# A change to a kernel

A Trainium2 kernel in raw Bass for eight cores. Each change is traced through the code before it is run; then its result is given, and at the end why.

## The inputs

From the reference program:

~~~python
kernel_name = 'mk_cond_resid_d2_seqx_r8_51d876'
~~~

The reference program's inputs, by name, type and shape, before any split over the cores:

~~~text
x: float32 [8, 128, 256]
cond_2048: float32 [8, 256]
L0_cond_Wq: float32 [128, 128]
L0_cond_Wo: float32 [128, 128]
L1_cond_ada_w: float32 [256, 1536]
L1_cond_ada_b: float32 [1536]
L1_cond_qkv_w: float32 [256, 6144]
L1_cond_qkv_b: float32 [6144]
L1_cond_out_w: float32 [2048, 256]
L1_cond_out_b: float32 [256]
L1_cond_ffn_w1: float32 [256, 1024]
L1_cond_ffn_b1: float32 [1024]
L1_cond_ffn_w2: float32 [1024, 256]
L1_cond_ffn_b2: float32 [256]
~~~

## The kernel

This version passes the check below. Parts that the changes do not touch are left out, as marked.

~~~python
from contextlib import ExitStack
import concourse.bass as bass
from concourse import mybir
F32 = mybir.dt.float32
F32R = mybir.dt.float32r
ALU = mybir.AluOpType
ACT = mybir.ActivationFunctionType
AX = mybir.AxisListType
P = 128
CORES = 8
T = 256
D = 128
NH0, DK = 8, 16
NH1, DH = 16, 128
DIM, INNER, MLP = T, NH1 * DH, 4 * T
KT = DIM // P
NEG = 1e30
LN_EPS = 1e-6
HEAD_ROWS = 32
MASK_ROW = DK
MAX_ROW = DK + 1
TILES = 2
TILE_HEADS = NH0 // TILES
HALF_SCALE1 = float(DH) ** -0.25
ROW = 32
ROWS = P // ROW
PAIRS = NH1 // 2
HPG = 4
GROUPS = NH1 // HPG
MB = MLP // P
AT = 4
V_STEPS = (0, 3, 5)
SPLIT_MB = MB - 2
FIRST_BUSY, LN_BUSY = 6, (4, 3)
X_IN, W_REP, ROLES = 0, T, T + TILES * P
FRONT = ROLES + 3
MASK, TEMB, ADA_B, QKV_B, B1 = 0, T, T + 2, T + 14, T + 62
TABLE = T + 70
def row_roles():
    import numpy as np
    t = np.zeros((P, 3), np.float32)
    for j in range(TILE_HEADS):
        o = j * HEAD_ROWS
        t[o:o + DK, 0] = DK ** -0.5
        t[o + MASK_ROW] = NEG, -NEG, 1.0
        t[o + MAX_ROW, 1] = 1.0
    return t
def build_program(nc, front, table, rows, wo_t, ada_w, w_qk, w_v, w_out, w_1, w_2, out):
    ctx = ExitStack()
    with ctx:
        def sb(name, shape, dt=F32):
            return ctx.enter_context(nc.sbuf_tensor(name, shape, dt))
        semaphores = {}
        def s(name):
            if name not in semaphores:
                semaphores[name] = ctx.enter_context(nc.semaphore("s_" + name))
            return semaphores[name]
        head = sb("head", [P, FRONT])
        x_in = head[:, X_IN:X_IN + T]
# ... lines 60 to 67 left out
        ident = sb("ident", [P, P])
        ada = sb("ada", [P, 3, KT, 2 * DIM])
        temb_wide = sb("temb_wide", [P, KT, ROW])
        mod_rows = sb("mod_rows", [P, 2, P])
        gate_rows = sb("gate_rows", [P, 2, P])
        mod = sb("mod", [P, 8])
# ... lines 74 to 77 left out
        moments = sb("moments", [P, 2, 2])
        deviation = sb("deviation", [P, 2])
        rstd = sb("rstd", [P, 2])
# ... lines 81 to 83 left out
        left = sb("left", [P, TILES, T])
        right = sb("right", [P, TILES, T])
        left_max = sb("left_max", [P, TILES, T])
        max_cols = sb("max_cols", [P, TILES, 2, P])
# ... lines 88 to 91 left out
        exp0 = sb("exp0", [P, NH0, 2, T])
        w1 = exp0[:, 0:4, :, :].rearrange("p h k t -> p (h k t)").rearrange("p (k n) -> p k n", k=KT)
        w2 = exp0[:, 4:8, :, :].rearrange("p h k t -> p (h k t)").rearrange("p (m n) -> p m n", m=MB)
        wqk = sb("wqk", [P, PAIRS, KT, 4, DH])
# ... lines 96 to 105 left out
        x2 = sb("x2", [P, DIM])
        warm = sb("warm", [P, 4])
        xn = sb("xn", [P, DIM])
        x1 = sb("x1", [P, KT, D])
        x2_t = sb("x2_t", [P, KT, D])
        result = sb("result", [P, DIM])
        prob = sb("prob", [P, 2, 2, D])
        prob_t = sb("prob_t", [P, 2, 2 * D])
        at = sb("at", [P, AT, 2, D])
        x_gate = sb("x_gate", [P, DIM])
        x_base = sb("x_base", [P, DIM])
        hidden = sb("hidden", [P, MB, D])
        hidden_h = sb("hidden_h", [P, MB, D], F32R)
        hidden_l = sb("hidden_l", [P, MB, D], F32R)
        banks = [ctx.enter_context(nc.psum_tensor(f"bank{i}", [P, 512], F32)) for i in range(8)]
        bank_z, bank_values, bank_warm = banks[4:6], banks[6], banks[7]
        bank_sums, bank_context, bank_out0 = (banks[0], banks[4]), (banks[1], banks[5]), banks[6]
        bank_rows, bank_mod, bank_gates = (banks[0], banks[3], banks[0]), (banks[1], banks[5]), [banks[i] for i in (3, 4, 5, 7)]
        bank_x1 = banks[4:6]
        bank_qk = banks[0:2]
        bank_v = banks[2]
        bank_s = banks[3:5]
        bank_t, bank_o = (banks[5], banks[0]), banks[7]
        bank_a = [banks[6]] * (PAIRS - 2) + [banks[1], banks[2]]
        bank_x2 = banks[3:5]
        bank_h = [banks[i] for i in (0, 1, 2, 5)]
        bank_f = banks[6]
        def three(pe, dst, ah, al, bh, bl, start, stop):
            pe.matmul(dst, al, bh, start=start, stop=False)
            pe.matmul(dst, ah, bl, start=False, stop=False)
            return pe.matmul(dst, ah, bh, start=False, stop=stop)
        def ln_moments(dve, l, src, ready, count):
            dve.wait_ge(ready, count)
            dve.bn_stats(stats[:, l, :], src).then_inc(s(f"ln_sums{l}"), 1)
            dve.wait_ge(s(f"ln_sums{l}"), 1)
            dve.bn_aggr(moments[:, l, :], stats[:, l, :]).then_inc(s(f"ln_moments{l}"), 1)
        def ln_deviation(act, l):
            if l == 0:
                act.wait_ge(s("epsilon"), 1)
            act.wait_ge(s(f"ln_moments{l}"), 1)
            act.activation(deviation[:, l:l + 1], moments[:, l, 1:2], ACT.Sqrt, bias=epsilon[:, :]).then_inc(s(f"ln_deviation{l}"), 1)
        def ln_normal(dve, l, src):
            dve.wait_ge(s(f"ln_deviation{l}"), 1)
            dve.reciprocal(rstd[:, l:l + 1], deviation[:, l:l + 1]).then_inc(s(f"ln_rstd{l}"), 1)
            dve.wait_ge(s(f"ln_rstd{l}"), 1)
            dve.tensor_scalar(xn[:, :], src, moments[:, l, 0:1], rstd[:, l:l + 1],
                              ALU.subtract, ALU.mult).then_inc(s(f"ln_normal{l}"), 1)
        def ln_turn(pe, l, bank):
            pe.wait_ge(s(f"ln_normal{l}"), 1)
            for k in range(KT):
                pe.transpose(bank[k][:, 0:P], xn[:, k * P:(k + 1) * P], ident[:, :]).then_inc(s(f"ln_turned{l}"), 1)
        def ln_modulate_act(act, l, bank, dst):
            act.wait_ge(s("modulation"), l + 1)
            act.wait_ge(s(f"ln_turned{l}"), 1)
            act.activation(dst[:, 0, :], bank[0][:, 0:P], ACT.Identity, bias=mod[:, 4 * l:4 * l + 1],
                           scale=mod[:, 4 * l + 2:4 * l + 3]).then_inc(s(f"ln_modulated{l}"), 1)
        def ln_modulate_dve(dve, l, bank, dst):
            dve.wait_ge(s("modulation"), l + 1)
            dve.wait_ge(s(f"ln_turned{l}"), 2)
            dve.tensor_scalar(dst[:, 1, :], bank[1][:, 0:P], mod[:, 4 * l + 3:4 * l + 4], mod[:, 4 * l + 1:4 * l + 2],
                              ALU.mult, ALU.add).then_inc(s(f"ln_modulated{l}"), 1)
        blk = ctx.enter_context(nc.Block())
        @blk.sync
        def _(sp):
            def load_ada(part):
                sp.dma_start(ada[:, part, :, :].rearrange("p k n -> p (k n)"), ada_w[part]).then_inc(s(f"ld_ada{part}"), 16)
            def load_qk(p):
                sp.dma_start(wqk[:, p, :, :, :].rearrange("p k w n -> p (k w n)"), w_qk[p])\
                  .then_inc(s(f"ld_qk{p}"), 16)
            def load_chunk(what, g):
                dst = (wv if what == "v" else wo)[:, g, :, :].rearrange("p a n -> p (a n)")
                sp.dma_start(dst, (w_v if what == "v" else w_out)[g]).then_inc(s(f"ld_{what}{g}"), 16)
            sp.dma_start(head[:, :], front).then_inc(s("ld_front"), 16)
            sp.dma_start(tab[:, :], table).then_inc(s("ld_table"), 16)
            sp.wait_ge(s("ld_front"), 16)
            load_ada(0)
            sp.dma_start(w_o[:, :, :, :], wo_t).then_inc(s("ld_w_o"), 16)
            load_qk(0)
            load_ada(1)
            load_qk(1)
            load_chunk("v", 0)
            sp.dma_start(row_b[:, :, :].rearrange("p a n -> p (a n)"), rows).then_inc(s("ld_rows"), 16)
            load_chunk("o", 0)
            load_qk(2)
            load_chunk("v", 1)
            load_qk(3)
            load_chunk("o", 1)
            load_qk(4)
            load_chunk("v", 2)
            load_ada(2)
            sp.wait_ge(s("weighed"), 2)
            sp.wait_ge(s("qk_biased"), 2)
            sp.dma_start(w2.rearrange("p m n -> p (m n)"), w_2).then_inc(s("ld_w2"), 16)
            sp.wait_ge(s("qk_biased"), 3)
            load_qk(5)
            load_chunk("o", 2)
            sp.wait_ge(s("qk_biased"), 4)
            load_qk(6)
            load_chunk("v", 3)
            sp.wait_ge(s("qk_biased"), 5)
            load_qk(7)
            load_chunk("o", 3)
            sp.wait_ge(s("qk_biased"), 6)
            sp.dma_start(w1.rearrange("p k n -> p (k n)"), w_1).then_inc(s("ld_w1"), 16)
            sp.wait_ge(s("result"), 1)
            sp.dma_start(out, result[:, :]).then_inc(s("stored"), 16)
            sp.wait_ge(s("stored"), 16)
        @blk.gpsimd
        def _(pool):
            pool.memset(ident[:, :], 0.0).then_inc(s("zeroed"), 1)
            pool.memset(ones_c[:, :, :], 0.0).then_inc(s("zeroed"), 1)
            pool.wait_ge(s("zeroed"), 2)
            pool.affine_select(out=ident[:, :], in_=ident[:, :], compare_op=ALU.not_equal, fill=1.0, base=0,
                               pattern=[[-1, P]], channel_multiplier=1).then_inc(s("constants"), 1)
            for a in range(2):
                pool.memset(ones_c[:, a, 16 * a:16 * a + 16], 1.0).then_inc(s("constants"), 1)
            pool.memset(max_cols[:, :, :, :], 0.0).then_inc(s("max_columns_zeroed"), 1)
            pool.memset(v_cols[:, :, :, :, :], 0.0).then_inc(s("value_columns_zeroed"), 1)
            pool.memset(epsilon[:, :], LN_EPS).then_inc(s("epsilon"), 1)
            pool.wait_ge(s("ld_table"), 16)
            for l in range(2):
                last = pool.tensor_scalar(mod_b[:, 4 * l:4 * l + 4], tab[:, ADA_B + 6 * l:ADA_B + 6 * l + 4], 1.0, 0.0,
                                          ALU.mult, ALU.add)
            last.then_inc(s("mod_b_copied"), 1)
            pool.wait_ge(s("mod_b_copied"), 1)
            scales = mod_b[:, :].rearrange("p (l i) -> p l i", l=2)[:, :, 2:4]
            pool.tensor_scalar(scales, scales, 1.0, None, ALU.add).then_inc(s("mod_b"), 1)
            pool.tensor_scalar(temb_wide[:, :, :], temb[:, :].unsqueeze(2).to_broadcast([P, KT, ROW]), 1.0, None, ALU.mult)\
                .then_inc(s("temb_wide"), 1)
            pool.tensor_scalar(qk_b[:, :].rearrange("p (h w) -> p w h", w=2),
                               qkv_b[:, 0:2 * NH1].rearrange("p (w h) -> p w h", w=2), HALF_SCALE1, None, ALU.mult)                .then_inc(s("qk_bias"), 1)
            pool.wait_ge(s("ln_modulated0"), KT)
            pool.wait_ge(s("rows_read"), 2)
            pool.tensor_tensor(gate_rows[:, 1, :], gate_rows[:, 0, :], row_b[:, 1, :], ALU.mult).then_inc(s("gate_bias_rows"), 1)
            pool.wait_ge(s("gates"), ROWS)
            for g in range(GROUPS):
                pool.wait_ge(s(f"ld_o{g}"), 16)
                pool.tensor_tensor(wo[:, g, :, :], wo[:, g, :, :],
                                   gate_bc[:, 0, :].unsqueeze(1).to_broadcast([P, HPG, DIM]), ALU.mult)\
                    .then_inc(s("weights_gated"), 1)
            for i in range(SPLIT_MB // 2):
                two = slice(2 * i, 2 * i + 2)
                pool.wait_ge(s("w2_gated"), i + 1)
                pool.tensor_scalar(w2_h[:, two, :], w2[:, two, :], 1.0, 0.0, ALU.mult, ALU.add).then_inc(s("w2_high"), 1)
                pool.wait_ge(s("w2_high"), i + 1)
                pool.tensor_tensor(w2_l[:, two, :], w2[:, two, :], w2_h[:, two, :].bitcast(F32), ALU.subtract)\
                    .then_inc(s("w2_split"), 1)
            pool.wait_ge(s("ln_modulated1"), KT)
            pool.tensor_tensor(x_base[:, :], x_base[:, :], x2[:, :], ALU.add).then_inc(s("x_base"), 1)
        @blk.tensor
        def _(pe):
            def keep_busy(n, bank):
                for _ in range(n):
                    pe.matmul(bank[:, 0:P], ones, ones, start=True, stop=True)
            def queries(g):
                if g == 0:
                    pe.wait_ge(s("ld_front"), 16)
                pe.matmul(bank_z[g][:, 0:T], w_rep[:, g, :], x_in[:, :], start=True, stop=True).then_inc(s("queries"), 1)
            def values():
                for k in range(2):
                    mm = pe.matmul(bank_values[:, k * P:(k + 1) * P], x_in[:, k * P:(k + 1) * P], w_q,
                                   start=True, stop=True)
                mm.then_inc(s("values"), 1)
            def scores_qk(g):
                pe.wait_ge(s("right"), g + 1)
                for k in range(2):
                    for j in range(TILE_HEADS):
                        o = HEAD_ROWS * j
                        if g == 1 and k == 0 and j == 2:
                            pe.wait_ge(s("value_columns"), 1)
                        mm = pe.matmul(banks[TILE_HEADS * g + j][:, k * T:(k + 1) * T],
                                       left[o:o + MAX_ROW, g, k * P:(k + 1) * P], right[o:o + MAX_ROW, g, :],
                                       start=True, stop=True)
                        if k == 1:
                            mm.then_inc(s("scores_q"), 1)
            def max_rows(g):
                pe.wait_ge(s("row_max"), TILE_HEADS * (g + 1))
                if g == 0:
                    pe.wait_ge(s("constants"), 3)
                for k in range(2):
                    mm = pe.transpose(banks[TILE_HEADS * g][:, k * P:(k + 1) * P], max_cols[:, g, k, :], ident[:, :])
                mm.then_inc(s("max_rows"), 1)
            def scores_kq(g):
                pe.wait_ge(s("left_with_max"), g + 1)
                for k in range(2):
                    for j in range(TILE_HEADS):
                        o = HEAD_ROWS * j
                        mm = pe.matmul(banks[TILE_HEADS * g + j][:, k * T:(k + 1) * T],
                                       right[o:o + MAX_ROW + 1, g, k * P:(k + 1) * P],
                                       left_max[o:o + MAX_ROW + 1, g, :], start=True, stop=True)
                        if k == 1:
                            mm.then_inc(s("scores_k"), 1)
            def rows_of(part, last=True):
                if part == 0:
                    pe.wait_ge(s("temb_wide"), 1)
                pe.wait_ge(s(f"ld_ada{part}"), 16)
                for k in range(KT):
                    for j in range(ROWS):
                        mm = pe.matmul(bank_rows[part][ROW * j:ROW * (j + 1), 0:P], temb_wide[:, k, :],
                                       ada[:, part, k, j * P:(j + 1) * P], start=(k == 0), stop=(last and k == KT - 1))
                if last:
                    mm.then_inc(s("rows"), 1)
            def gate_rows_of():
                rows_of(1, last=False)
                pe.wait_ge(s("ld_rows"), 16)
                for j in range(ROWS):
                    mm = pe.matmul(bank_rows[1][ROW * j:ROW * (j + 1), 0:P], ones[ROW * j:ROW * j + 1, 0:ROW],
                                   row_b[ROW * j:ROW * j + 1, 0, :], start=False, stop=True)
                mm.then_inc(s("rows"), 1)
            def turn_modulation(l):
                pe.wait_ge(s("rows_read"), 1 if l == 0 else 3)
                pe.transpose(bank_mod[l][:, 0:P], mod_rows[:, l, :], ident[:, :]).then_inc(s("modulation_turned"), 1)
            def spread():
                pe.wait_ge(s("rows_read"), 2)
                pe.wait_ge(s("gate_bias_rows"), 1)
                for a in range(2):
                    for j in range(ROWS):
                        mm = pe.matmul(bank_gates[j][:, a * P:(a + 1) * P], ones[ROW * j:ROW * j + 1, :],
                                       gate_rows[ROW * j:ROW * j + 1, a, :], start=True, stop=True)
                mm.then_inc(s("spread"), 1)
            def weigh(bank, a, k, columns):
                for half in range(2):
                    for j in range(4):
                        h = 4 * a + j
                        mm = pe.matmul(bank[32 * j:32 * j + 32, 0:P], columns(k, h, half),
                                       exp0[:, h, k, half * P:(half + 1) * P],
                                       start=(k == 0 and half == 0), stop=(k == 1 and half == 1))
                return mm
            def sums(a):
                pe.wait_ge(s("exps"), TILE_HEADS * (a + 1))
                for k in range(2):
                    mm = weigh(bank_sums[a], a, k, lambda k, h, half: ones_c[:, half, :])
                mm.then_inc(s("summed"), 1)
            def context(a):
                for k in range(2):
                    mm = weigh(bank_context[a], a, k, lambda k, h, half: v_cols[:, k, h, half, :])
                mm.then_inc(s("weighed"), 1)
            def add_input():
                pe.wait_ge(s("exps"), NH0 - 1)
                pe.matmul(bank_out0[:, 0:T], ident[:, :], x_in[:, :], start=True, stop=False)
            def project(a):
                pe.wait_ge(s("normalised"), a + 1)
                if a == 0:
                    pe.wait_ge(s("ld_w_o"), 16)
                for half in range(2):
                    mm = pe.matmul(bank_out0[:, half * P:(half + 1) * P], w_o[:, a, half, :], context0[:, a, :],
                                   start=False, stop=(a == 1 and half == 1))
                mm.then_inc(s("projected"), 1)
            def busy_after(h, bank):
                pe.wait_ge(s("row_max"), h)
                keep_busy(2, bank)
            keep_busy(FIRST_BUSY, bank_warm)
            for g in range(TILES):
                queries(g)
            values()
            keep_busy(1, bank_warm)
            scores_qk(0)
            scores_qk(1)
            for h in range(TILE_HEADS - 1):
                busy_after(h + 1, banks[h])
            max_rows(0)
            keep_busy(2, banks[1])
            scores_kq(0)
            for h in range(TILE_HEADS + 1, NH0 - 1):
                busy_after(h + 1, banks[h])
            max_rows(1)
            keep_busy(2, banks[5])
            scores_kq(1)
            sums(0)
            context(0)
            add_input()
            sums(1)
            context(1)
            project(0)
            project(1)
            rows_of(0)
            gate_rows_of()
            turn_modulation(0)
            keep_busy(2, bank_warm)
            ln_turn(pe, 0, bank_x1)
            keep_busy(2, bank_warm)
            def project_qk(p):
                pe.wait_ge(s(f"ld_qk{p}"), 16)
                if p >= 2:
                    pe.wait_ge(s("qk_biased"), p - 1)
                for w in range(4):
                    for k in range(KT):
                        mm = pe.matmul(bank_qk[p % 2][:, w * D:(w + 1) * D], wqk[:, p, k, w, :], x1[:, k, :],
                                       start=(k == 0), stop=(k == KT - 1))
                mm.then_inc(s("qk_products"), 1)
            def project_v(g):
                pe.wait_ge(s(f"ld_v{g}"), 16)
                if g:
                    pe.wait_ge(s("v_read"), g)
                for k in range(KT):
                    mm = pe.matmul(bank_v[:, :], x1[:, k, :], wv[:, g, k, :], start=(k == 0), stop=(k == KT - 1))
                mm.then_inc(s("v_products"), 1)
            def scores(p):
                if p >= 2:
                    pe.wait_ge(s("exps1"), p - 1)
                pe.wait_ge(s("qk_biased"), p + 1)
                if p == 0:
                    pe.wait_ge(s("residuals"), ROWS)
                for a in range(2):
                    mm = pe.matmul(bank_s[p % 2][:, a * D:(a + 1) * D], qk[:, p % 2, 2 * a, :], qk[:, p % 2, 2 * a + 1, :],
                                   start=True, stop=True)
                mm.then_inc(s("scores"), 1)
            def turn(p):
                pe.wait_ge(s("probs"), p + 1)
                if 1 <= p < PAIRS - 1:
                    pe.wait_ge(s("probs_t"), p)
                for a in range(2):
                    mm = pe.transpose(bank_t[p // (PAIRS - 1)][:, a * D:(a + 1) * D], prob[:, p % 2, a, :], ident[:, :])
                mm.then_inc(s("probs_turned"), 1)
            def attend(p):
                pe.wait_ge(s("probs_t"), p + 1)
                pe.wait_ge(s("v_read"), p // 2 + 1)
                if p == 0:
                    pe.wait_ge(s("layer0_kept"), 1)
                if 0 < p < PAIRS - 2:
                    pe.wait_ge(s("attention"), p)
                for a in range(2):
                    j = 2 * (p % 2) + a
                    mm = pe.matmul(bank_a[p][:, a * D:(a + 1) * D], v_sb[:, (p // 2) % 2, j * DH:(j + 1) * DH],
                                   prob_t[:, p % 2, a * D:(a + 1) * D], start=True, stop=True)
                mm.then_inc(s("attended"), 1)
            def out_project(p):
                pe.wait_ge(s("attention"), p + 1)
                if p % 2 == 0:
                    pe.wait_ge(s("weights_gated"), p // 2 + 1)
                for a in range(2):
                    mm = pe.matmul(bank_o[:, 0:DIM], at[:, p % AT, a, :], wo[:, p // 2, 2 * (p % 2) + a, :],
                                   start=(p == 0 and a == 0), stop=(p == PAIRS - 1 and a == 1))
                mm.then_inc(s("out_products"), 1)
            pe.wait_ge(s("ln_modulated0"), KT)
            project_qk(0)
            project_qk(1)
            spread()
            project_v(0)
            scores(0)
            scores(1)
            for p in range(PAIRS - 2):
                project_qk(p + 2)
                turn(p)
                if p in V_STEPS:
# ... lines 451 to 463 left out
            out_project(PAIRS - 1)
            rows_of(2)
            turn_modulation(1)
            keep_busy(LN_BUSY[0], bank_h[1])
            ln_turn(pe, 1, bank_x2)
            keep_busy(LN_BUSY[1], bank_h[1])
            def ffn_in(m):
                if m == 0:
                    pe.wait_ge(s("ln_modulated1"), KT)
                    pe.wait_ge(s("ld_w1"), 16)
                if m >= len(bank_h):
                    pe.wait_ge(s("hidden"), m - len(bank_h) + 1)
                for k in range(KT):
                    mm = pe.matmul(bank_h[m % len(bank_h)][:, 0:D], w1[:, k, m * P:(m + 1) * P], x2_t[:, k, :],
                                   start=(k == 0), stop=(k == KT - 1))
                mm.then_inc(s("hidden_products"), 1)
            def ffn_out(m):
                start, stop = m == 0, m == MB - 1
                if m < SPLIT_MB:
                    pe.wait_ge(s("w2_split"), m // 2 + 1)
                    pe.wait_ge(s("hidden_low"), m + 1)
                    three(pe, bank_f[:, 0:DIM], hidden_h[:, m, :], hidden_l[:, m, :], w2_h[:, m, :], w2_l[:, m, :],
                          start, stop)
                else:
                    pe.wait_ge(s("w2_gated"), m // 2 + 1)
                    pe.wait_ge(s("hidden"), m + 1)
                    mm = pe.matmul(bank_f[:, 0:DIM], hidden[:, m, :], w2[:, m, :], start=start, stop=stop)
                if m == MB - 1:
                    mm.then_inc(s("ffn_products"), 1)
            for m in range(3):
                ffn_in(m)
            for m in range(MB):
                if m + 3 < MB:
                    ffn_in(m + 3)
                ffn_out(m)
        @blk.scalar
        def _(act):
            act.activation(warm[:, 0:1], ones[:, 0:1], ACT.Exp)
            for g in range(TILES):
                act.wait_ge(s("left"), g + 1)
                act.activation(right[:, g, :], left[:, g, :], ACT.Identity, bias=role[:, 1:2], scale=role[:, 0:1])\
                   .then_inc(s("right"), 1)
            def exponentials(h):
                act.wait_ge(s("scores_k"), h + 1)
                act.activation(exp0[:, h, :, :].rearrange("p k t -> p (k t)"), banks[h][:, :], ACT.Exp)\
                   .then_inc(s("exps"), 1)
            def value_columns():
                act.wait_ge(s("values"), 1)
                act.wait_ge(s("value_columns_zeroed"), 1)
                v = bank_values[:, 0:2 * P].rearrange("p (k h e) -> p k h e", k=2, h=NH0)
                for half in range(2):
                    for k in range(2):
                        last = act.activation(v_cols[:, k, :, half, 16 * half:16 * half + 16], v[:, k, :, :], ACT.Copy)
                last.then_inc(s("value_columns"), 1)
            value_columns()
            for h in range(NH0):
                exponentials(h)
            def read_rows(part, dst):
                act.wait_ge(s("rows"), part + 1)
                act.activation(dst, bank_rows[part][:, 0:P], ACT.Copy).then_inc(s("rows_read"), 1)
            act.activation(warm[:, 2:3], ones[:, 0:1], ACT.Sqrt)
            read_rows(0, mod_rows[:, 0, :])
            ln_deviation(act, 0)
            ln_modulate_act(act, 0, bank_x1, x1)
            read_rows(1, gate_rows[:, 0, :])
            act.activation(warm[:, 0:1], ones[:, 0:1], ACT.Exp)
            act.activation(xm[:, :], bank_out0[:, 0:T], ACT.Copy).then_inc(s("layer0_kept"), 1)
            act.wait_ge(s("spread"), 1)
            for j in range(ROWS):
                act.activation(gate_bc[:, j // 2, j % 2 * P:(j % 2 + 1) * P], bank_gates[j][:, 0:P], ACT.Copy)\
                   .then_inc(s("gates"), 1)
            def softmax_exp(p):
                act.wait_ge(s("row_max1"), p + 1)
                if p >= 2:
                    act.wait_ge(s("probs_turned"), p - 1)
                    act.wait_ge(s("inverse_sums1"), p - 1)
                for a in range(2):
                    last = act.activation(prob[:, p % 2, a, :], bank_s[p % 2][:, a * D:(a + 1) * D], ACT.Exp,
                                          bias=nmax1[:, p % 2, a:a + 1], scale=1.0, accum_out=sum1[:, p % 2, a:a + 1])
                last.then_inc(s("exps1"), 1)
            def values_out(g):
                act.wait_ge(s("v_products"), g + 1)
                if g >= 2:
                    act.wait_ge(s("attended"), 2 * (g - 1))
                act.activation(v_sb[:, g % 2, :], bank_v[:, :], ACT.Copy).then_inc(s("v_read"), 1)
            def probs_out(p):
                act.wait_ge(s("probs_turned"), p + 1)
                if p >= 2:
                    act.wait_ge(s("attended"), p - 1)
                act.activation(prob_t[:, p % 2, :], bank_t[p // (PAIRS - 1)][:, 0:2 * D], ACT.Copy).then_inc(s("probs_t"), 1)
# ... lines 554 to 562 left out
                softmax_exp(p + 2)
            probs_out(PAIRS - 1)
            act.activation(warm[:, 3:4], ones[:, 0:1], ACT.Sqrt)
            read_rows(2, mod_rows[:, 1, :])
            ln_deviation(act, 1)
            act.activation(warm[:, 1:2], nmax1[:, 0, 0:1], ACT.Gelu)
            ln_modulate_act(act, 1, bank_x2, x2_t)
            for m in range(MB):
                act.wait_ge(s("hidden_products"), m + 1)
                act.activation(hidden[:, m, :], bank_h[m % len(bank_h)][:, 0:D], ACT.Gelu,
                               bias=tab[:, B1 + m:B1 + m + 1], scale=1.0).then_inc(s("hidden"), 1)
        @blk.vector
        def _(dve):
            def left_operand(g):
                dve.wait_ge(s("queries"), g + 1)
                dve.scalar_tensor_tensor(left[:, g, :], bank_z[g][:, 0:T], role[:, 2:3], mask_bc[:, :], ALU.add, ALU.mult)\
                   .then_inc(s("left"), 1)
            def row_max(h):
                g, j = divmod(h, TILE_HEADS)
                if h == 0:
                    dve.wait_ge(s("max_columns_zeroed"), 1)
                dve.wait_ge(s("scores_q"), h + 1)
                dve.tensor_reduce(max_cols[:, g, :, HEAD_ROWS * j + MAX_ROW],
                                  banks[h][:, :].rearrange("p (k t) -> p k t", k=2), AX.X, ALU.max, negate=True)\
                   .then_inc(s("row_max"), 1)
            def left_with_max(g):
                dve.wait_ge(s("max_rows"), g + 1)
                dve.tensor_tensor(left_max[:, g, :], banks[TILE_HEADS * g][:, 0:T], left[:, g, :], ALU.add)\
                   .then_inc(s("left_with_max"), 1)
            def divide(a):
                dve.wait_ge(s("summed"), a + 1)
                dve.reciprocal(inv_sum0[:, a, :], bank_sums[a][:, 0:P]).then_inc(s("inverse_sums"), 1)
                dve.wait_ge(s("inverse_sums"), a + 1)
                dve.wait_ge(s("weighed"), a + 1)
                dve.tensor_tensor(context0[:, a, :], bank_context[a][:, 0:P], inv_sum0[:, a, :], ALU.mult)\
                   .then_inc(s("normalised"), 1)
            def modulation(l):
                dve.wait_ge(s("modulation_turned"), l + 1)
                if l == 0:
                    dve.wait_ge(s("mod_b"), 1)
                dve.tensor_tensor(mod[:, 4 * l:4 * l + 4], bank_mod[l][:, 0:P].rearrange("p (j r) -> p j r", j=ROWS)[:, :, 0],
                                  mod_b[:, 4 * l:4 * l + 4], ALU.add).then_inc(s("modulation"), 1)
            dve.wait_ge(s("ld_table"), 16)
            for g in range(TILES):
                left_operand(g)
            for h in range(TILE_HEADS + 1):
                row_max(h)
            left_with_max(0)
            for h in range(TILE_HEADS + 1, NH0):
                row_max(h)
            left_with_max(1)
            divide(0)
            divide(1)
            ln_moments(dve, 0, bank_out0[:, 0:T], s("projected"), 2)
            ln_normal(dve, 0, bank_out0[:, 0:T])
            modulation(0)
            ln_modulate_dve(dve, 0, bank_x1, x1)
            def qk_biased(p):
                dve.wait_ge(s("qk_products"), p + 1)
                if p >= 2:
                    dve.wait_ge(s("scores"), p - 1)
                if p == 0:
                    dve.wait_ge(s("qk_bias"), 1)
                dve.scalar_tensor_tensor(qk[:, p % 2, :, :], bank_qk[p % 2][:, :].rearrange("p (w n) -> p w n", w=4), HALF_SCALE1,
                                         qk_b[:, 4 * p:4 * p + 4].unsqueeze(2).to_broadcast([P, 4, D]), ALU.mult, ALU.add)                   .then_inc(s("qk_biased"), 1)
            def softmax_max(p):
                dve.wait_ge(s("scores"), p + 1)
                if p >= 2:
                    dve.wait_ge(s("exps1"), p - 1)
                dve.tensor_reduce(nmax1[:, p % 2, :], bank_s[p % 2][:, 0:2 * D].rearrange("p (a t) -> p a t", a=2),
                                  AX.X, ALU.max, negate=True).then_inc(s("row_max1"), 1)
            def softmax_divide(p):
                dve.wait_ge(s("exps1"), p + 1)
                dve.reciprocal(inv1[:, p % 2, :], sum1[:, p % 2, :]).then_inc(s("inverse_sums1"), 1)
                dve.wait_ge(s("inverse_sums1"), p + 1)
                dve.tensor_tensor(prob[:, p % 2, :, :], prob[:, p % 2, :, :],
                                  inv1[:, p % 2, :].unsqueeze(2).to_broadcast([P, 2, D]), ALU.mult)\
                   .then_inc(s("probs"), 1)
            def attention_biased(p):
                dve.wait_ge(s("attended"), p + 1)
                if p >= AT:
                    dve.wait_ge(s("out_products"), p - AT + 1)
                dve.tensor_tensor(at[:, p % AT, :, :], bank_a[p][:, 0:2 * D].rearrange("p (a n) -> p a n", a=2),
                                  qkv_b[:, 2 * NH1 + 2 * p:2 * NH1 + 2 * p + 2].unsqueeze(2).to_broadcast([P, 2, D]),
                                  ALU.add).then_inc(s("attention"), 1)
            def gate_w2(i):
                if i == 0:
                    dve.wait_ge(s("ld_w2"), 16)
                two = slice(2 * i, 2 * i + 2)
                dve.tensor_tensor(w2[:, two, :], w2[:, two, :], gate_bc[:, 1, :].unsqueeze(1).to_broadcast([P, 2, DIM]),
                                  ALU.mult).then_inc(s("w2_gated"), 1)
            def residuals():
                dve.wait_ge(s("layer0_kept"), 1)
                for j in range(ROWS):
                    half = slice(j % 2 * P, (j % 2 + 1) * P)
                    dve.wait_ge(s("gates"), j + 1)
                    dve.tensor_tensor((x_gate if j < 2 else x_base)[:, half], bank_gates[j][:, P:2 * P], xm[:, half], ALU.add)\
                       .then_inc(s("residuals"), 1)
# ... lines 661 to 668 left out
            for p in range(PAIRS - 2):
                if p:
                    qk_biased(p + 2)
                if 1 <= p <= MB // 2:
                    gate_w2(p - 1)
                softmax_max(p + 2)
                attention_biased(p)
                softmax_divide(p + 2)
            attention_biased(PAIRS - 2)
            attention_biased(PAIRS - 1)
            dve.wait_ge(s("out_products"), PAIRS)
            dve.tensor_tensor(x2[:, :], bank_o[:, 0:DIM], x_gate[:, :], ALU.add).then_inc(s("attention_out"), 1)
            ln_moments(dve, 1, x2[:, :], s("attention_out"), 1)
            ln_normal(dve, 1, x2[:, :])
            modulation(1)
            ln_modulate_dve(dve, 1, bank_x2, x2_t)
            for m in range(SPLIT_MB):
                dve.wait_ge(s("hidden"), m + 1)
                dve.tensor_copy(hidden_h[:, m, :], hidden[:, m, :]).then_inc(s("hidden_high"), 1)
                dve.wait_ge(s("hidden_high"), m + 1)
                dve.tensor_tensor(hidden_l[:, m, :], hidden[:, m, :], hidden_h[:, m, :].bitcast(F32), ALU.subtract)\
                   .then_inc(s("hidden_low"), 1)
            dve.wait_ge(s("ffn_products"), 1)
            dve.wait_ge(s("x_base"), 1)
            dve.tensor_tensor(result[:, :], bank_f[:, 0:DIM], x_base[:, :], ALU.add).then_inc(s("result"), 1)
def lay_out(inputs):
    import numpy as np
# ... lines 696 to 701 left out
    for half in range(2):
# ... lines 703 to 728 left out
def kernel(**inputs):
# ... lines 730 to 734 left out
    aps = {n: nc.dram_tensor(n + "_dram", a.shape, mybir.dt.from_np(a.dtype), kind="ExternalInput").ap()
           for n, a in cores[0].items()}
    aps["out"] = nc.dram_tensor("out_dram", (D, DIM), F32, kind="ExternalOutput").ap()
# ... lines 738 to 742 left out
~~~

## The check

Each version is built for the chip and then run in the instruction-level simulator with its race detector on. The run must end, and the outputs must be finite and agree with the reference within bounds. A version can fail by a data race, a semaphore race, a deadlock, NaN or inf, wrong values, a read of memory that it has not written, or a refusal by the build. The simulator fills memory that was never written with NaN and refuses most reads of bytes that still belong to an earlier tile.

## Change 1, to the kernel above

~~~diff
--- before.py
+++ after.py
@@ -21,6 +21,7 @@
 MAX_ROW = DK + 1
 TILES = 2
 TILE_HEADS = NH0 // TILES
+SETS = (0, 4), (4, 2), (6, 2)
 HALF_SCALE1 = float(DH) ** -0.25
 ROW = 32
 ROWS = P // ROW
@@ -120,7 +121,7 @@
         banks = [ctx.enter_context(nc.psum_tensor(f"bank{i}", [P, 512], F32)) for i in range(8)]
         bank_z, bank_values, bank_warm = banks[4:6], banks[6], banks[7]
         bank_sums, bank_context, bank_out0 = (banks[0], banks[4]), (banks[1], banks[5]), banks[6]
-        bank_rows, bank_mod, bank_gates = (banks[0], banks[3], banks[0]), (banks[1], banks[5]), [banks[i] for i in (3, 4, 5, 7)]
+        bank_rows, bank_mod, bank_gates = (banks[6], banks[3], banks[0]), (banks[2], banks[5]), [banks[i] for i in (3, 4, 5, 7)]
         bank_x1 = banks[4:6]
         bank_qk = banks[0:2]
         bank_v = banks[2]
@@ -148,22 +149,24 @@
             dve.wait_ge(s(f"ln_deviation{l}"), 1)
             dve.reciprocal(rstd[:, l:l + 1], deviation[:, l:l + 1]).then_inc(s(f"ln_rstd{l}"), 1)
             dve.wait_ge(s(f"ln_rstd{l}"), 1)
-            dve.tensor_scalar(xn[:, :], src, moments[:, l, 0:1], rstd[:, l:l + 1],
-                              ALU.subtract, ALU.mult).then_inc(s(f"ln_normal{l}"), 1)
+            for k in range(KT):
+                half = slice(k * P, (k + 1) * P)
+                dve.tensor_scalar(xn[:, half], src[:, half], moments[:, l, 0:1], rstd[:, l:l + 1],
+                                  ALU.subtract, ALU.mult).then_inc(s(f"ln_normal{l}"), 1)
         def ln_turn(pe, l, bank):
-            pe.wait_ge(s(f"ln_normal{l}"), 1)
             for k in range(KT):
+                pe.wait_ge(s(f"ln_normal{l}"), k + 1)
                 pe.transpose(bank[k][:, 0:P], xn[:, k * P:(k + 1) * P], ident[:, :]).then_inc(s(f"ln_turned{l}"), 1)
-        def ln_modulate_act(act, l, bank, dst):
+        def ln_modulate_act(act, l, k, bank, dst):
             act.wait_ge(s("modulation"), l + 1)
-            act.wait_ge(s(f"ln_turned{l}"), 1)
-            act.activation(dst[:, 0, :], bank[0][:, 0:P], ACT.Identity, bias=mod[:, 4 * l:4 * l + 1],
-                           scale=mod[:, 4 * l + 2:4 * l + 3]).then_inc(s(f"ln_modulated{l}"), 1)
-        def ln_modulate_dve(dve, l, bank, dst):
+            act.wait_ge(s(f"ln_turned{l}"), k + 1)
+            act.activation(dst[:, k, :], bank[k][:, 0:P], ACT.Identity, bias=mod[:, 4 * l + k:4 * l + k + 1],
+                           scale=mod[:, 4 * l + 2 + k:4 * l + 3 + k]).then_inc(s(f"ln_modulated{l}_{k}"), 1)
+        def ln_modulate_dve(dve, l, k, bank, dst):
             dve.wait_ge(s("modulation"), l + 1)
-            dve.wait_ge(s(f"ln_turned{l}"), 2)
-            dve.tensor_scalar(dst[:, 1, :], bank[1][:, 0:P], mod[:, 4 * l + 3:4 * l + 4], mod[:, 4 * l + 1:4 * l + 2],
-                              ALU.mult, ALU.add).then_inc(s(f"ln_modulated{l}"), 1)
+            dve.wait_ge(s(f"ln_turned{l}"), k + 1)
+            dve.tensor_scalar(dst[:, k, :], bank[k][:, 0:P], mod[:, 4 * l + 2 + k:4 * l + 3 + k], mod[:, 4 * l + k:4 * l + k + 1],
+                              ALU.mult, ALU.add).then_inc(s(f"ln_modulated{l}_{k}"), 1)
         blk = ctx.enter_context(nc.Block())
         @blk.sync
         def _(sp):
@@ -234,7 +237,7 @@
                 .then_inc(s("temb_wide"), 1)
             pool.tensor_scalar(qk_b[:, :].rearrange("p (h w) -> p w h", w=2),
                                qkv_b[:, 0:2 * NH1].rearrange("p (w h) -> p w h", w=2), HALF_SCALE1, None, ALU.mult)                .then_inc(s("qk_bias"), 1)
-            pool.wait_ge(s("ln_modulated0"), KT)
+            pool.wait_ge(s("ln_modulated0_1"), 1)
             pool.wait_ge(s("rows_read"), 2)
             pool.tensor_tensor(gate_rows[:, 1, :], gate_rows[:, 0, :], row_b[:, 1, :], ALU.mult).then_inc(s("gate_bias_rows"), 1)
             pool.wait_ge(s("gates"), ROWS)
@@ -250,7 +253,7 @@
                 pool.wait_ge(s("w2_high"), i + 1)
                 pool.tensor_tensor(w2_l[:, two, :], w2[:, two, :], w2_h[:, two, :].bitcast(F32), ALU.subtract)\
                     .then_inc(s("w2_split"), 1)
-            pool.wait_ge(s("ln_modulated1"), KT)
+            pool.wait_ge(s("ln_modulated1_0"), 1)
             pool.tensor_tensor(x_base[:, :], x_base[:, :], x2[:, :], ALU.add).then_inc(s("x_base"), 1)
         @blk.tensor
         def _(pe):
@@ -278,25 +281,38 @@
                                        start=True, stop=True)
                         if k == 1:
                             mm.then_inc(s("scores_q"), 1)
-            def max_rows(g):
-                pe.wait_ge(s("row_max"), TILE_HEADS * (g + 1))
-                if g == 0:
+                        elif g == 0 and j == 0:
+                            mm.then_inc(s("first_scores_q"), 1)
+            def max_rows(i):
+                first, n = SETS[i]
+                g, o = first // TILE_HEADS, HEAD_ROWS * (first % TILE_HEADS)
+                m = HEAD_ROWS * n
+                pe.wait_ge(s("row_max"), first + n)
+                if i == 0:
                     pe.wait_ge(s("constants"), 3)
                 for k in range(2):
-                    mm = pe.transpose(banks[TILE_HEADS * g][:, k * P:(k + 1) * P], max_cols[:, g, k, :], ident[:, :])
+                    mm = pe.matmul(banks[first][o:o + m, k * P:(k + 1) * P], max_cols[:, g, k, o:o + m], ident[:, :],
+                                   start=True, stop=True)
                 mm.then_inc(s("max_rows"), 1)
-            def scores_kq(g):
-                pe.wait_ge(s("left_with_max"), g + 1)
+            def scores_kq(i):
+                first, n = SETS[i]
+                pe.wait_ge(s("left_with_max"), i + 1)
+                if i == 2:
+                    pe.wait_ge(s("rows_read"), 1)
                 for k in range(2):
-                    for j in range(TILE_HEADS):
+                    for h in range(first, first + n):
+                        g, j = divmod(h, TILE_HEADS)
                         o = HEAD_ROWS * j
-                        mm = pe.matmul(banks[TILE_HEADS * g + j][:, k * T:(k + 1) * T],
+                        mm = pe.matmul(banks[h][:, k * T:(k + 1) * T],
                                        right[o:o + MAX_ROW + 1, g, k * P:(k + 1) * P],
                                        left_max[o:o + MAX_ROW + 1, g, :], start=True, stop=True)
                         if k == 1:
                             mm.then_inc(s("scores_k"), 1)
+                        elif h == 0:
+                            mm.then_inc(s("first_scores_k"), 1)
             def rows_of(part, last=True):
                 if part == 0:
+                    pe.wait_ge(s("row_max"), NH0 - 1)
                     pe.wait_ge(s("temb_wide"), 1)
                 pe.wait_ge(s(f"ld_ada{part}"), 16)
                 for k in range(KT):
@@ -366,21 +382,24 @@
             max_rows(0)
             keep_busy(2, banks[1])
             scores_kq(0)
-            for h in range(TILE_HEADS + 1, NH0 - 1):
+            for h in range(TILE_HEADS, TILE_HEADS + 2):
                 busy_after(h + 1, banks[h])
-            max_rows(1)
-            keep_busy(2, banks[5])
-            scores_kq(1)
+                if h == 5:
+                    max_rows(1)
+                    scores_kq(1)
+            rows_of(0)
+            max_rows(2)
+            keep_busy(2, banks[7])
+            scores_kq(2)
             sums(0)
             context(0)
+            turn_modulation(0)
             add_input()
             sums(1)
             context(1)
             project(0)
             project(1)
-            rows_of(0)
             gate_rows_of()
-            turn_modulation(0)
             keep_busy(2, bank_warm)
             ln_turn(pe, 0, bank_x1)
             keep_busy(2, bank_warm)
@@ -392,6 +411,14 @@
                     for k in range(KT):
                         mm = pe.matmul(bank_qk[p % 2][:, w * D:(w + 1) * D], wqk[:, p, k, w, :], x1[:, k, :],
                                        start=(k == 0), stop=(k == KT - 1))
+                mm.then_inc(s("qk_products"), 1)
+            def project_first_qk():
+                pe.wait_ge(s("ld_qk0"), 16)
+                for k in range(KT):
+                    pe.wait_ge(s(f"ln_modulated0_{k}"), 1)
+                    for w in range(4):
+                        mm = pe.matmul(bank_qk[0][:, w * D:(w + 1) * D], wqk[:, 0, k, w, :], x1[:, k, :],
+                                       start=(k == 0 and w == 0), stop=(k == KT - 1 and w == 3))
                 mm.then_inc(s("qk_products"), 1)
             def project_v(g):
                 pe.wait_ge(s(f"ld_v{g}"), 16)
@@ -437,8 +464,7 @@
                     mm = pe.matmul(bank_o[:, 0:DIM], at[:, p % AT, a, :], wo[:, p // 2, 2 * (p % 2) + a, :],
                                    start=(p == 0 and a == 0), stop=(p == PAIRS - 1 and a == 1))
                 mm.then_inc(s("out_products"), 1)
-            pe.wait_ge(s("ln_modulated0"), KT)
-            project_qk(0)
+            project_first_qk()
             project_qk(1)
             spread()
             project_v(0)
@@ -467,10 +493,16 @@
             keep_busy(LN_BUSY[0], bank_h[1])
             ln_turn(pe, 1, bank_x2)
             keep_busy(LN_BUSY[1], bank_h[1])
+            def first_ffn_in():
+                pe.wait_ge(s("ld_w1"), 16)
+                for k in range(KT):
+                    pe.wait_ge(s(f"ln_modulated1_{k}"), 1)
+                    for m in range(len(bank_h)):
+                        mm = pe.matmul(bank_h[m][:, 0:D], w1[:, k, m * P:(m + 1) * P], x2_t[:, k, :],
+                                       start=(k == 0), stop=(k == KT - 1))
+                        if k == KT - 1:
+                            mm.then_inc(s("hidden_products"), 1)
             def ffn_in(m):
-                if m == 0:
-                    pe.wait_ge(s("ln_modulated1"), KT)
-                    pe.wait_ge(s("ld_w1"), 16)
                 if m >= len(bank_h):
                     pe.wait_ge(s("hidden"), m - len(bank_h) + 1)
                 for k in range(KT):
@@ -490,11 +522,10 @@
                     mm = pe.matmul(bank_f[:, 0:DIM], hidden[:, m, :], w2[:, m, :], start=start, stop=stop)
                 if m == MB - 1:
                     mm.then_inc(s("ffn_products"), 1)
-            for m in range(3):
-                ffn_in(m)
+            first_ffn_in()
             for m in range(MB):
-                if m + 3 < MB:
-                    ffn_in(m + 3)
+                if 0 < m <= MB - len(bank_h):
+                    ffn_in(m + len(bank_h) - 1)
                 ffn_out(m)
         @blk.scalar
         def _(act):
@@ -504,6 +535,12 @@
                 act.activation(right[:, g, :], left[:, g, :], ACT.Identity, bias=role[:, 1:2], scale=role[:, 0:1])\
                    .then_inc(s("right"), 1)
             def exponentials(h):
+                if h == 0:
+                    act.wait_ge(s("first_scores_k"), 1)
+                    act.activation(exp0[:, 0, 0, :], banks[0][:, 0:T], ACT.Exp)
+                    act.wait_ge(s("scores_k"), 1)
+                    act.activation(exp0[:, 0, 1, :], banks[0][:, T:2 * T], ACT.Exp).then_inc(s("exps"), 1)
+                    return
                 act.wait_ge(s("scores_k"), h + 1)
                 act.activation(exp0[:, h, :, :].rearrange("p k t -> p (k t)"), banks[h][:, :], ACT.Exp)\
                    .then_inc(s("exps"), 1)
@@ -516,15 +553,16 @@
                         last = act.activation(v_cols[:, k, :, half, 16 * half:16 * half + 16], v[:, k, :, :], ACT.Copy)
                 last.then_inc(s("value_columns"), 1)
             value_columns()
-            for h in range(NH0):
-                exponentials(h)
             def read_rows(part, dst):
                 act.wait_ge(s("rows"), part + 1)
                 act.activation(dst, bank_rows[part][:, 0:P], ACT.Copy).then_inc(s("rows_read"), 1)
+            for h in range(NH0):
+                exponentials(h)
+                if h == 2:
+                    read_rows(0, mod_rows[:, 0, :])
             act.activation(warm[:, 2:3], ones[:, 0:1], ACT.Sqrt)
-            read_rows(0, mod_rows[:, 0, :])
             ln_deviation(act, 0)
-            ln_modulate_act(act, 0, bank_x1, x1)
+            ln_modulate_act(act, 0, 0, bank_x1, x1)
             read_rows(1, gate_rows[:, 0, :])
             act.activation(warm[:, 0:1], ones[:, 0:1], ACT.Exp)
             act.activation(xm[:, :], bank_out0[:, 0:T], ACT.Copy).then_inc(s("layer0_kept"), 1)
@@ -566,7 +604,7 @@
             read_rows(2, mod_rows[:, 1, :])
             ln_deviation(act, 1)
             act.activation(warm[:, 1:2], nmax1[:, 0, 0:1], ACT.Gelu)
-            ln_modulate_act(act, 1, bank_x2, x2_t)
+            ln_modulate_act(act, 1, 1, bank_x2, x2_t)
             for m in range(MB):
                 act.wait_ge(s("hidden_products"), m + 1)
                 act.activation(hidden[:, m, :], bank_h[m % len(bank_h)][:, 0:D], ACT.Gelu,
@@ -581,13 +619,22 @@
                 g, j = divmod(h, TILE_HEADS)
                 if h == 0:
                     dve.wait_ge(s("max_columns_zeroed"), 1)
+                    dve.wait_ge(s("first_scores_q"), 1)
+                    dve.tensor_reduce(max_cols[:, 0, 0:1, MAX_ROW], banks[0][:, 0:T].unsqueeze(1), AX.X, ALU.max, negate=True)
+                    dve.wait_ge(s("scores_q"), 1)
+                    dve.tensor_reduce(max_cols[:, 0, 1:2, MAX_ROW], banks[0][:, T:2 * T].unsqueeze(1), AX.X, ALU.max, negate=True)\
+                       .then_inc(s("row_max"), 1)
+                    return
                 dve.wait_ge(s("scores_q"), h + 1)
                 dve.tensor_reduce(max_cols[:, g, :, HEAD_ROWS * j + MAX_ROW],
                                   banks[h][:, :].rearrange("p (k t) -> p k t", k=2), AX.X, ALU.max, negate=True)\
                    .then_inc(s("row_max"), 1)
-            def left_with_max(g):
-                dve.wait_ge(s("max_rows"), g + 1)
-                dve.tensor_tensor(left_max[:, g, :], banks[TILE_HEADS * g][:, 0:T], left[:, g, :], ALU.add)\
+            def left_with_max(i):
+                first, n = SETS[i]
+                g, o = first // TILE_HEADS, HEAD_ROWS * (first % TILE_HEADS)
+                m = HEAD_ROWS * n
+                dve.wait_ge(s("max_rows"), i + 1)
+                dve.tensor_tensor(left_max[o:o + m, g, :], banks[first][o:o + m, 0:T], left[o:o + m, g, :], ALU.add)\
                    .then_inc(s("left_with_max"), 1)
             def divide(a):
                 dve.wait_ge(s("summed"), a + 1)
@@ -608,15 +655,17 @@
             for h in range(TILE_HEADS + 1):
                 row_max(h)
             left_with_max(0)
-            for h in range(TILE_HEADS + 1, NH0):
+            for h in range(TILE_HEADS + 1, NH0 - 1):
                 row_max(h)
             left_with_max(1)
+            row_max(NH0 - 1)
+            left_with_max(2)
             divide(0)
+            modulation(0)
             divide(1)
             ln_moments(dve, 0, bank_out0[:, 0:T], s("projected"), 2)
-            ln_normal(dve, 0, bank_out0[:, 0:T])
-            modulation(0)
-            ln_modulate_dve(dve, 0, bank_x1, x1)
+            ln_normal(dve, 0, bank_out0)
+            ln_modulate_dve(dve, 0, 1, bank_x1, x1)
             def qk_biased(p):
                 dve.wait_ge(s("qk_products"), p + 1)
                 if p >= 2:
@@ -679,9 +728,9 @@
             dve.wait_ge(s("out_products"), PAIRS)
             dve.tensor_tensor(x2[:, :], bank_o[:, 0:DIM], x_gate[:, :], ALU.add).then_inc(s("attention_out"), 1)
             ln_moments(dve, 1, x2[:, :], s("attention_out"), 1)
-            ln_normal(dve, 1, x2[:, :])
             modulation(1)
-            ln_modulate_dve(dve, 1, bank_x2, x2_t)
+            ln_normal(dve, 1, x2)
+            ln_modulate_dve(dve, 1, 0, bank_x2, x2_t)
             for m in range(SPLIT_MB):
                 dve.wait_ge(s("hidden"), m + 1)
                 dve.tensor_copy(hidden_h[:, m, :], hidden[:, m, :]).then_inc(s("hidden_high"), 1)
~~~

### Trace

1. Hunks in order.
- `SETS = (0, 4), (4, 2), (6, 2)` is new: (first head, count).
- `bank_rows[0]` moves from bank 0 to bank 6; `bank_mod[0]` from bank 1 to bank 2.
- `ln_normal` writes `xn` in two halves, and `ln_turn` waits per half. The modulate helpers take `k` and increment `ln_modulated{l}_{k}`.
- gpsimd: two waits move to `ln_modulated0_1` and `ln_modulated1_0`.
- tensor: `first_scores_q`, `first_scores_k`; `max_rows` and `scores_kq` go by set; `max_rows` becomes a matmul against `ident`. `rows_of(0)` waits `row_max` 7 and moves before `max_rows(2)`. `turn_modulation(0)` moves after `context(0)`.
- `project_first_qk` and `first_ffn_in` are new; the FFN loop is shifted.
- scalar: head 0's exponential is split; `read_rows(0)` runs after head 2; modulate halves are assigned per engine.
- vector: `row_max(0)` is split; three `left_with_max` calls; `modulation(l)` moves earlier.

2. `ln_normal`. Layer 0 passes `bank_out0` and slices `src[:, half]`, columns 0:128 then 128:256, the same 256 columns as before. `ln_normal0` reaches 1 then 2, and the transposes wait for 1 and 2. Transpose 0 writes bank 4 while DVE reads bank 6 for half 1, so the banks are separate. In layer 1 the source is `x2` in SBUF. This closes at `pe.wait_ge(s(f"ln_normal{l}"), k + 1)`.

3. Modulate indices. For l=0, k=0 on ACT: bias `mod[:, 0:1]`, scale `mod[:, 2:3]`. For k=1 on DVE: scale column 3, shift column 1. Layer 1 swaps the engines: DVE k=0 uses columns 6 and 4, ACT k=1 uses 7 and 5. Each new semaphore has one incrementing instruction. Pool's `x_base` addition waits for `ln_modulated1_0`, which DVE posts after `x2` and the residuals, so the inputs exist.

4. Split head 0. Is bank 0's first half read while PE writes the second half? `scores_qk(0)` runs k=0, j=0 into bank 0 columns 0:256 and increments `first_scores_q`. It then does j=1,2,3 in banks 1 to 3, and only then k=1, j=0 in bank 0 columns 256:512. DVE waits `first_scores_q` 1 and reads columns 0:256 while nothing orders PE's later write to the same bank. The byte ranges are disjoint, but the Trainium skill's PSUM page says two engines on one bank × quadrant collide whatever the columns. This is a possible conflict. ACT has the same shape with `first_scores_k`. Operand shapes are sound: `max_cols[:, 0, 0:1, MAX_ROW]` is [128,1] and the input is [128,1,256].

5. `max_rows` by set. i=0: first 0, o=0, m=128, bank 0, waits `row_max` 4. i=1: bank 4, partitions 0:64, waits `row_max` 6. i=2: first=6, n=2, g=1, o=64, m=64, so it writes `banks[6][64:128, k*P:(k+1)*P]`, waiting `row_max` 8. The output start of 64 is a legal column tile. `left_with_max(2)` reads `banks[6][64:128, 0:256]` and `left[64:128]`, matching partitions.

6. `rows_of(0)` in the new bank. It waits `row_max` 7, so DVE has read heads 0 to 6 and bank 6's scores are spent. The bank's earlier value products are also gone, because `scores_qk(1)` waits `value_columns`. The loop then writes `bank_rows[0][ROW * j:ROW * (j + 1), 0:P]` for j=0..3: bank 6, partitions 0:128, columns 0:128. The last matmul increments `rows` to 1.

7. Who reads those rows, and before which overwrite? ACT does, in `read_rows(0, mod_rows[:, 0, :])`, after `exponentials(2)`: wait `rows` 1, copy `banks[6][:, 0:P]`, increment `rows_read`. PE's next calls after `rows_of(0)` are `max_rows(2)`, `keep_busy(2, banks[7])` and `scores_kq(2)`. The wait `pe.wait_ge(s("rows_read"), 1)` stands inside `scores_kq` for i == 2, that is after `max_rows(2)`. By step 5, `max_rows(2)` with k=0 writes bank 6, partitions 64:128, columns 0:128. Those are exactly rows j=2 and j=3, the scale rows, in the bytes ACT is to copy.

8. Does another path order ACT's copy before `max_rows(2)`? Its wait is `row_max` 8. `row_max(7)` on DVE follows `left_with_max(1)`, which waits `max_rows` 2, a PE increment made before `rows_of(0)`. `row_max(7)` itself waits `scores_q` 8, from `scores_qk(1)`, whose ACT inputs are `right` and `value_columns`. None of these comes from `read_rows(0)`. In the other direction, ACT's copy waits only `rows` 1 and its own earlier exponentials. So PE's write and ACT's read of bank 6, partitions 64:128, columns 0:128 are unordered. If PE goes first, ACT copies negated maxima in place of scale rows; if they overlap, the bank collides.

9. DVE's `left_with_max(2)` also reads bank 6 with no wait on `rows_read`, so it can meet ACT's copy in the same bank. That is a second unordered pair, a bank conflict between two reads.

10. Remaining waits. `scores_kq(2)` needs `rows_read` 1, which ACT gives after head 2, from `scores_kq(0)`: no cycle. `sums(0)` waits `exps` 4, so banks 0 to 3 are free for `sums`, `context(0)` in bank 1 and `turn_modulation(0)` in bank 2. DVE does `divide(0)`, `modulation(0)`, `divide(1)`, matching the PE order.

11. `project_first_qk`: `start` only at k=0, w=0 clears bank 0's bits. w=1..3 at k=0 find clear bits and overwrite; k=1 adds. This matches the idiom on the Trainium skill's PSUM page. DVE waits `qk_products` 1.

12. `first_ffn_in` covers m=0..3 in banks 0, 1, 2, 5. The loop calls `ffn_in(m+3)` for m=1..4, giving 4..7; the first waits `hidden` 1 and the last `hidden` 4. `hidden_products` reaches 8. Bank 5's modulation read by DVE precedes `ln_modulated1_0`, so it is closed. Lines 451 to 463 are left out but do not touch the finding.

13. Weighing: step 7 is unordered on every schedule, with overlapping bytes in one bank. Wrong modulation values would follow only after that race; the disjoint-column pairs of step 4 are weaker. No build refusal or cycle was found. The forecast is a data race on bank 6 between `max_rows(2)` and `read_rows(0)`.

Verdict before the run: it fails with a data race (chance of passing: 4 in 100).

### Result

The version failed with a data race.

~~~text
PsumBankConflict: PSUM bank conflict (core 0): DVE READ(bank0) and the earlier PE WRITE(bank0) both use PSUM bank 0, partitions 0-31, and nothing orders them: the earlier instruction is PE instruction #16 and engine DVE is only synchronized with PE instructions through #12.
Prior Instruction I-152 :  PE Matmult out=[dt.float32@bank0_set+256:[[512, 128], [1, 256]]] in=[dt.float32@right_set:[[512, 17], [1, 256]], dt.float32@left_set+128:[[512, 17], [1, 128]]] start_tensor_calc=True stop_tensor_calc=True tile_size=(32, 128) tile_position=(0, 0)  update:S[s_scores_q]++1
Current Instruction I-789 : DVE TensorReduce wait:S[s_first_scores_q]>=1 out=[dt.float32@max_cols_set+17:[[512, 128], [128, 1]]] in=[dt.float32@bank0_set:[[512, 128], [1, 1], [1, 256]]] op=AluOpType.max axis=AxisListType.X negate=True 
~~~

## Trying a fix

Step 4: I-789 is `row_max(0)` reading bank 0; I-152 (#16) is head 0's k=1 matmul, beyond #12. Head 0's halves must finish together, first. `exponentials(0)` repeats it; steps 7 and 9 need `rows_read` earlier; the `xm` copy can meet `ln_normal`'s second bank 6 read.

~~~diff
--- before.py
+++ after.py
@@ -272,6 +272,6 @@
             def scores_qk(g):
                 pe.wait_ge(s("right"), g + 1)
-                for k in range(2):
-                    for j in range(TILE_HEADS):
+                for heads in (range(1), range(1, TILE_HEADS)):
+                    for k, j in [(k, j) for k in range(2) for j in heads]:
                         o = HEAD_ROWS * j
                         if g == 1 and k == 0 and j == 2:
@@ -282,6 +282,4 @@
                         if k == 1:
                             mm.then_inc(s("scores_q"), 1)
-                        elif g == 0 and j == 0:
-                            mm.then_inc(s("first_scores_q"), 1)
             def max_rows(i):
                 first, n = SETS[i]
@@ -291,4 +289,6 @@
                 if i == 0:
                     pe.wait_ge(s("constants"), 3)
+                if i == 2:
+                    pe.wait_ge(s("rows_read"), 1)
                 for k in range(2):
                     mm = pe.matmul(banks[first][o:o + m, k * P:(k + 1) * P], max_cols[:, g, k, o:o + m], ident[:, :],
@@ -298,8 +298,6 @@
                 first, n = SETS[i]
                 pe.wait_ge(s("left_with_max"), i + 1)
-                if i == 2:
-                    pe.wait_ge(s("rows_read"), 1)
-                for k in range(2):
-                    for h in range(first, first + n):
+                for heads in (range(first, first + 1), range(first + 1, first + n)):
+                    for k, h in [(k, h) for k in range(2) for h in heads]:
                         g, j = divmod(h, TILE_HEADS)
                         o = HEAD_ROWS * j
@@ -309,6 +307,4 @@
                         if k == 1:
                             mm.then_inc(s("scores_k"), 1)
-                        elif h == 0:
-                            mm.then_inc(s("first_scores_k"), 1)
             def rows_of(part, last=True):
                 if part == 0:
@@ -536,10 +532,4 @@
                    .then_inc(s("right"), 1)
             def exponentials(h):
-                if h == 0:
-                    act.wait_ge(s("first_scores_k"), 1)
-                    act.activation(exp0[:, 0, 0, :], banks[0][:, 0:T], ACT.Exp)
-                    act.wait_ge(s("scores_k"), 1)
-                    act.activation(exp0[:, 0, 1, :], banks[0][:, T:2 * T], ACT.Exp).then_inc(s("exps"), 1)
-                    return
                 act.wait_ge(s("scores_k"), h + 1)
                 act.activation(exp0[:, h, :, :].rearrange("p k t -> p (k t)"), banks[h][:, :], ACT.Exp)\
@@ -566,4 +556,5 @@
             read_rows(1, gate_rows[:, 0, :])
             act.activation(warm[:, 0:1], ones[:, 0:1], ACT.Exp)
+            act.wait_ge(s("ln_normal0"), KT)
             act.activation(xm[:, :], bank_out0[:, 0:T], ACT.Copy).then_inc(s("layer0_kept"), 1)
             act.wait_ge(s("spread"), 1)
@@ -620,10 +611,4 @@
                 if h == 0:
                     dve.wait_ge(s("max_columns_zeroed"), 1)
-                    dve.wait_ge(s("first_scores_q"), 1)
-                    dve.tensor_reduce(max_cols[:, 0, 0:1, MAX_ROW], banks[0][:, 0:T].unsqueeze(1), AX.X, ALU.max, negate=True)
-                    dve.wait_ge(s("scores_q"), 1)
-                    dve.tensor_reduce(max_cols[:, 0, 1:2, MAX_ROW], banks[0][:, T:2 * T].unsqueeze(1), AX.X, ALU.max, negate=True)\
-                       .then_inc(s("row_max"), 1)
-                    return
                 dve.wait_ge(s("scores_q"), h + 1)
                 dve.tensor_reduce(max_cols[:, g, :, HEAD_ROWS * j + MAX_ROW],
~~~

Head 0 now gets both halves before the other heads, so its early readers follow every write to bank 0, and `scores_q` and `scores_k` still count heads in order. `rows_read` 1 precedes `max_rows(2)` and needs only `scores_kq(0)` and `rows_of(0)`, so no cycle arises. `ln_normal0` 2 orders the `xm` copy. The left-out attention lines and the matmul that replaced the transpose remain the main risks. Chance of passing: 85 in 100.

The patched version passed the check.

The pass confirms the patched orders together; no hunk ran alone, nor did the version run on a chip. It is a cure that keeps an early start for head 0 but gives up the start at half a bank. "must finish together, first" is too strong: waiting for `scores_q` 1 suffices without the reordering. "every write to bank 0" holds only within one pass of scores: later PE calls write bank 0 again, after `row_max` counts that include head 0. "needs only" leaves out the waits inside `rows_of(0)`, on `row_max` 7, `temb_wide` and `ld_ada0`; none of them depends on `max_rows(2)`. Moving the rows off bank 6 is another possible place.

## Why change 1 failed

The deciding rule is on the Trainium skill's PSUM page: two engines must be ordered by bank and 32-partition quadrant, not by column. Before the change, `row_max(0)` waited `scores_q` 1 and `exponentials(0)` waited `scores_k` 1, each posted by the last matmul of that pass into bank 0.

A chip is exposed too: the page measured TensorE writes against VectorE reads at disjoint columns raising `PSUM_COLLISION` when the accesses overlap, mostly with wrong data for the reader. Whether these two overlap in time was not measured.

The trace in hindsight. The kind of failure was right, but the pair named in the forecast was not the one reported: step 13 chose bank 6, while the message names bank 0, which step 4 had already described.

- Step 13, "the disjoint-column pairs of step 4 are weaker": the reported pair is one of them, and it is just as unordered.
- Step 2, "This closes at": `ln_turned0` 1 now follows only the first half of `ln_normal`, so ACT's `xm` copy of bank 6 was unordered with DVE's read of the second half. The patched version adds `act.wait_ge(s("ln_normal0"), KT)`.

The bank 6 faults of steps 7 to 9 follow from the code, but no run reported them. The patched version orders them by waiting for `rows_read` 1 before `max_rows(2)` writes.

To carry over. When a change lets a PSUM access start earlier, for example after the first half of a bank, check that it is ordered against every access by another engine to the same bank and 32-partition quadrant, reads included, even when the columns are disjoint.
